# Splitting the vector engine's routing rank step in two, and reordering how the transposed score maxima are merged out of PSUM

A Trainium2 kernel in raw Bass, reviewed for correctness before it was run.

## The reference

~~~python
import numpy as np
import jax
import jax.numpy as jnp
def _softmax(x, axis=-1):
    return jax.nn.softmax(x, axis=axis)
def _gelu(x):
    return jax.nn.gelu(x, approximate=True)
def _silu(x):
    return jax.nn.silu(x)
def _sigmoid(x):
    return jax.nn.sigmoid(x)
def _layernorm(x, axis=-1, eps=1e-05):
    m = jnp.mean(x, axis=axis, keepdims=True)
    v = jnp.var(x, axis=axis, keepdims=True)
    return (x - m) / jnp.sqrt(v + eps)
def _scatter_add(tgt, idx, src, axis=0):
    return tgt.at[idx].add(src)
def _segment_sum(src, seg, n):
    return jax.ops.segment_sum(src, seg, n)
kernel_name = 'mk_seq_postln_d1_jaxref_r4_b8af93'
def setup_inputs(seed: int=0):
    np.random.seed(seed)
    _w = jnp.asarray
    def _L0_attn_setup():
        import jax, jax.numpy as jnp
        import numpy as np
        OFFSETS = sorted(set(range(0, 33)) | {48, 64, 96, 128, 192, 64, 96, 128, 192, 256, 384})
        B, N, D, H = (2, 512, 256, 16)
        HD = D // H
        def _shift(t, delta, n):
            if delta == 0:
                return t
            if delta >= n:
                return jnp.zeros_like(t)
            return jnp.pad(t[:, :, :n - delta], ((0, 0), (0, 0), (delta, 0), (0, 0)))
        key = jax.random.key(seed)
        ks = jax.random.split(key, 4)
        x = jax.random.normal(ks[0], (B, N, D), jnp.float32)
        Wqkv = jax.random.normal(ks[1], (D, 3 * D), jnp.float32) * D ** (-0.5)
        bqkv = jnp.zeros((3 * D,), jnp.float32)
        Wout = jax.random.normal(ks[2], (D, D), jnp.float32) * D ** (-0.5)
        bout = jnp.zeros((D,), jnp.float32)
        Wgate = jax.random.normal(ks[3], (D, D), jnp.float32) * D ** (-0.5)
        bgate = jnp.full((D,), 2.0, jnp.float32)
        alphas = np.linspace(0.2, 2.0, H, dtype=np.float32)
        deltas = np.log1p(np.asarray(OFFSETS, dtype=np.float32))
        pos_bias = jnp.asarray(-deltas[:, None] * alphas[None, :], jnp.float32)
        return dict(x=x, Wqkv=Wqkv, bqkv=bqkv, Wout=Wout, bout=bout, Wgate=Wgate, bgate=bgate, pos_bias=pos_bias)
    _L0_attn_in = _L0_attn_setup()
    def _L0_ffn_setup():
        import jax, jax.numpy as jnp
        import numpy as np
        B, T, C, E, K, CAP, H = (8, 512, 256, 8, 2, 1024, 1024)
        key = jax.random.key(seed)
        ks = jax.random.split(key, 6)
        s = 0.02
        return {'x': jax.random.normal(ks[0], (B, T, C), jnp.float32), 'rw1': s * jax.random.normal(ks[1], (C, H), jnp.float32), 'rb1': jnp.zeros((H,), jnp.float32), 'rw2': s * jax.random.normal(ks[2], (H, E), jnp.float32), 'rb2': jnp.zeros((E,), jnp.float32), 'ew1': s * jax.random.normal(ks[3], (E, C, H), jnp.float32), 'eb1': jnp.zeros((E, H), jnp.float32), 'ew2': s * jax.random.normal(ks[4], (E, H, C), jnp.float32), 'eb2': jnp.zeros((E, C), jnp.float32)}
    _L0_ffn_in = _L0_ffn_setup()
    _d = {'L0_attn_x': _L0_attn_in['x'], 'L0_attn_Wqkv': _L0_attn_in['Wqkv'], 'L0_attn_bqkv': _L0_attn_in['bqkv'], 'L0_attn_Wout': _L0_attn_in['Wout'], 'L0_attn_bout': _L0_attn_in['bout'], 'L0_attn_Wgate': _L0_attn_in['Wgate'], 'L0_attn_bgate': _L0_attn_in['bgate'], 'L0_attn_pos_bias': _L0_attn_in['pos_bias'], 'L0_ffn_rw1': _L0_ffn_in['rw1'], 'L0_ffn_rb1': _L0_ffn_in['rb1'], 'L0_ffn_rw2': _L0_ffn_in['rw2'], 'L0_ffn_rb2': _L0_ffn_in['rb2'], 'L0_ffn_ew1': _L0_ffn_in['ew1'], 'L0_ffn_eb1': _L0_ffn_in['eb1'], 'L0_ffn_ew2': _L0_ffn_in['ew2'], 'L0_ffn_eb2': _L0_ffn_in['eb2']}
    _x0 = _d['L0_attn_x']
    _d['L0_attn_x'] = jax.random.normal(jax.random.fold_in(jax.random.key(seed), 1), (16, 512, 256), dtype=_x0.dtype)
    del _x0
    return _d
def reference(L0_attn_x, L0_attn_Wqkv, L0_attn_bqkv, L0_attn_Wout, L0_attn_bout, L0_attn_Wgate, L0_attn_bgate, L0_attn_pos_bias, L0_ffn_rw1, L0_ffn_rb1, L0_ffn_rw2, L0_ffn_rb2, L0_ffn_ew1, L0_ffn_eb1, L0_ffn_ew2, L0_ffn_eb2):
    def _L0_attn_ref(x, Wqkv, bqkv, Wout, bout, Wgate, bgate, pos_bias):
        import jax, jax.numpy as jnp
        import numpy as np
        OFFSETS = sorted(set(range(0, 33)) | {48, 64, 96, 128, 192, 64, 96, 128, 192, 256, 384})
        B, N, D, H = (2, 512, 256, 16)
        HD = D // H
        def _shift(t, delta, n):
            if delta == 0:
                return t
            if delta >= n:
                return jnp.zeros_like(t)
            return jnp.pad(t[:, :, :n - delta], ((0, 0), (0, 0), (delta, 0), (0, 0)))
        b, n, d = x.shape
        scale = HD ** (-0.5)
        qkv = x @ Wqkv + bqkv
        q, k, v = jnp.split(qkv, 3, axis=-1)
        q = q.reshape(b, n, H, HD).transpose(0, 2, 1, 3)
        k = k.reshape(b, n, H, HD).transpose(0, 2, 1, 3)
        v = v.reshape(b, n, H, HD).transpose(0, 2, 1, 3)
        scores = jnp.stack([jnp.einsum('bhnd,bhnd->bhn', q, _shift(k, delta, n)) for delta in OFFSETS], axis=-1) * scale
        scores = scores + pos_bias.T[None, :, None, :]
        invalid = jnp.arange(n)[:, None] < jnp.asarray(OFFSETS)[None, :]
        scores = jnp.where(invalid[None, None], -jnp.inf, scores)
        alpha = jax.nn.softmax(scores, axis=-1)
        out = jnp.zeros_like(q)
        for i, delta in enumerate(OFFSETS):
            out = out + alpha[..., i:i + 1] * _shift(v, delta, n)
        flat = out.transpose(0, 2, 1, 3).reshape(b, n, d)
        gate = jax.nn.sigmoid(x @ Wgate + bgate)
        return flat * gate @ Wout + bout
    def _L0_ffn_ref(x, rw1, rb1, rw2, rb2, ew1, eb1, ew2, eb2):
        import jax, jax.numpy as jnp
        import numpy as np
        B, T, C, E, K, CAP, H = (8, 512, 256, 8, 2, 1024, 1024)
        Bx, Tx, Cx = x.shape
        N = Bx * Tx
        logits = jax.nn.relu(x @ rw1 + rb1) @ rw2 + rb2
        vals, ids = jax.lax.top_k(logits, K)
        probs = jax.nn.softmax(vals, axis=-1)
        ids_f = ids.reshape(N * K)
        probs_f = probs.reshape(N * K)
        xr = jnp.repeat(x.reshape(N, Cx), K, axis=0)
        m = jax.nn.one_hot(ids_f, E, dtype=jnp.int32)
        pos = jnp.cumsum(m, axis=0) - 1
        pos_tok = jnp.take_along_axis(pos, ids_f[:, None], axis=1)[:, 0]
        keep = (pos_tok < CAP).astype(x.dtype)
        pos_c = jnp.clip(pos_tok, 0, CAP - 1)
        disp = jnp.zeros((E, CAP, Cx), x.dtype).at[ids_f, pos_c].add(xr * keep[:, None])
        h = jax.nn.relu(jnp.einsum('enc,ech->enh', disp, ew1) + eb1[:, None, :])
        eo = jnp.einsum('enh,ehc->enc', h, ew2) + eb2[:, None, :]
        y = eo[ids_f, pos_c] * (probs_f * keep)[:, None]
        return y.reshape(Bx, Tx, K, Cx).sum(axis=2)
    x = L0_attn_x
    x = _layernorm(x + _L0_attn_ref(x, L0_attn_Wqkv, L0_attn_bqkv, L0_attn_Wout, L0_attn_bout, L0_attn_Wgate, L0_attn_bgate, L0_attn_pos_bias), axis=-1)
    x = _layernorm(x + _L0_ffn_ref(x, L0_ffn_rw1, L0_ffn_rb1, L0_ffn_rw2, L0_ffn_rb2, L0_ffn_ew1, L0_ffn_eb1, L0_ffn_ew2, L0_ffn_eb2), axis=-1)
    return x
_drawn_inputs = setup_inputs
def setup_inputs(seed=0):
    import zlib
    import numpy as np
    out = dict(_drawn_inputs(seed))
    spreads = {'L0_attn_bqkv': (0.0, 0.1),
     'L0_attn_bout': (0.0, 0.1),
     'L0_attn_bgate': (2.0, 0.6),
     'L0_ffn_rb1': (0.0, 0.1),
     'L0_ffn_rb2': (0.0, 0.1),
     'L0_ffn_eb1': (0.0, 0.422),
     'L0_ffn_eb2': (0.0, 0.1)}
    factors = {}
    for name, (base, spread) in spreads.items():
        noise = np.random.default_rng([zlib.crc32(name.encode()), seed]).standard_normal(out[name].shape)
        drawn = base * np.exp(spread * noise) if base else spread * noise
        out[name] = jnp.asarray(drawn.astype(out[name].dtype))
    for name, factor in factors.items():
        out[name] = (out[name] * factor).astype(out[name].dtype)
    return out
~~~

## The kernel before

This version passed the check below.

Parts that the change does not touch are left out, as marked.

~~~python
import concourse.bass as bass
from concourse import mybir
from contextlib import ExitStack
import struct
FP32 = mybir.dt.float32
F16 = mybir.dt.float16
U32 = mybir.dt.uint32
I32 = mybir.dt.int32
ALU = mybir.AluOpType
ACT = mybir.ActivationFunctionType
AX = mybir.AxisListType
P = 128
B, N, D, H = 16, 512, 256, 16
HD = D // H
TILES = N // P
CT = D // P
OFFSETS = sorted(set(range(0, 33)) | {48, 64, 96, 128, 192, 256, 384})
NOFF = len(OFFSETS)
NEAR = 32
FAR_STEP = 16
E, CAP, FF = 8, 1024, 1024
HT = FF // P
TOK = B * N
SLOTS = E * CAP
TAIL = 8
ROW = 2 * D + TAIL
SPARE = N
LN_EPS = 1e-5
WS = 64.0
NEG = -1e30
NEG16 = -30000.0
DROPPED = 65536.0
TWO_ONES = struct.unpack("<f", struct.pack("<I", 0x3C003C00))[0]
PAIRS = H // 2
STACK = 64
MROW = 3 * HD
KST = MROW + 1
VW = 2 * HD + 1
OW = HD + 1
FAR_PAIRS, NEAR_PAIRS = 2, TILES
UNIT_PAIRS = FAR_PAIRS + NEAR_PAIRS
BLOCK = 32
GP_BANKS, ST_BANKS = 3, 3
CLEARINGS = 8
CLEARED_IN_SETUP = 6
SLOTS_OF = {
    0: [("proj", "qk0"), ("gate", "den1"), ("gate", "inv1")], 1: [("proj", "qk1"), ("gate", "mul")], 2: [("proj", "vg0")],
    3: [("rank", "l"), ("proj", "vg1")], 4: [("outp", "t")], 5: [("rank", "c")],
    6: [("outp", "w"), ("maxp", "near0")],
    7: [("outp", "y"), ("maxp", "near1")], 8: [("maxp", "near2"), ("maxp", "near3")],
    9: [("maxp", "far0")], 10: [("maxp", "far1"), ("rout", "t"), ("split", "x")],
    11: [("maxp", "t"), ("rout", "h0"), ("rank", "s0"), ("rank", "s1")],
    12: [("rout", "h1"), ("gate0", "den0"), ("gate0", "inv0")], 13: [("rout", "h2"), ("rank", "s2"), ("rank", "s3")], 14: [("rout", "h3")], 15: [("feat", "x")],
}
AHEAD = {"split": 2, "feat": 2, "proj": 1, "maxp": 1, "gate0": 0, "gate": -1, "outp": -1, "rout": -1, "rank": -2}
LATER = {("act", "proj", "vg0"): 2, ("act", "proj", "vg1"): 2, ("act", "gate", "mul"): 2, ("act", "rank", "l"): 3,
         ("pool", "gate", "mul"): 2,
         ("dve", "outp", "y"): 3,
         ("dve", "rout", "h0"): 2, ("dve", "rout", "h1"): 2, ("dve", "rout", "h2"): 2, ("dve", "rout", "h3"): 2}
UNITS = {("feat", "x"): 2, ("proj", "qk0"): 2, ("proj", "qk1"): 2, ("proj", "vg0"): 2, ("proj", "vg1"): 2,
         ("outp", "t"): 2, ("outp", "w"): 2, ("maxp", "near0"): 2, ("maxp", "near1"): 2, ("maxp", "near2"): 2,
         ("maxp", "near3"): 2, ("maxp", "far0"): 2, ("maxp", "far1"): 2,
         ("maxp", "t"): 1,
         ("rout", "t"): 2, ("rout", "h0"): 2, ("rout", "h1"): 2, ("rout", "h2"): 2, ("rout", "h3"): 2,
         ("rank", "l"): 1, ("rank", "c"): 1}
SCORES_AT = [-1, 0, 5, 7, 10, 12]
EXP_AT = [[-1, 1, 5, 8, 11, 13], [0, 1, 5, 8, 11, 13]]
SPLIT_AT = [1, 2, 6, 9, 12, 14]
VALUES_AT = [2, 4, 7, 10, 13, 16]
EVAC_AT = [3, 5, 8, 11, 14, 16]
GATED = {"den0": (0, 2), "inv0": (0, 2), "den1": (2, 4), "inv1": (2, 4)}
GATE_STEPS = len(GATED)
FIRST_LOOP, LAST_LOOP = 2, 13
# ... lines 74 to 114 left out
GP = gp_table()
GP_PER = (GP[3, "feat", "x", 0][1] - GP[2, "feat", "x", 0][1])
# ... lines 117 to 156 left out
def build(nc, x, Wqkv, bqkv, Wout, bout, Wgate, bgate, pos_bias,
# ... lines 158 to 160 left out
    def dram(name, shape, dt):
        return nc.dram_tensor(name, shape, dt, kind="Internal").ap()
# ... lines 163 to 172 left out
    with outer:
        def keep(name, shape, dt):
            return outer.enter_context(nc.sbuf_tensor(name, shape, dt))
# ... lines 176 to 180 left out
def attention(nc, g):
    ctx = ExitStack()
    with ctx:
        def sb(name, shape, dt):
            return ctx.enter_context(nc.sbuf_tensor(name, shape, dt))
        def pb(name, shape, dt):
            return ctx.enter_context(nc.psum_tensor(name, shape, dt))
        def sem(name):
            return ctx.enter_context(nc.semaphore(name))
# ... lines 190 to 212 left out
        expert_row = sb("expert_row", [P, TILES, E], FP32)
        taken = sb("taken", [P, E], FP32)
        token_id = sb("token_id", [P, TILES], FP32)
        xin = sb("xin", [P, TILES, D], FP32)
        x16 = sb("x16", [P, 2, TILES, D], F16)
        featT = sb("featT", [P, 2, CT, N], F16)
        rows32 = sb("rows32", [P, 4, N], FP32)
        qk16 = sb("qk16", [P, 2, 4, N], F16)
        qs = [sb(f"qs{i}", [P, PAIRS, N], F16) for i in range(2)]
        ks = [sb(f"ks{i}", [P, PAIRS, N], F16) for i in range(2)]
        vg32 = sb("vg32", [P, 2, 2 * D], FP32)
        vs = sb("vs", [P, TILES, H, VW], F16)
        eg = [sb(f"eg{i}", [P, TILES * H, HD], FP32) for i in range(2)]
        m_near = sb("m_near", [P, TILES, 2, PAIRS], F16)
        m_far = sb("m_far", [P, TILES, 2, PAIRS], F16)
        m_nearT = sb("m_nearT", [H, N], F16)
        mT = sb("mT", [H, N], F16)
        p32 = sb("p32", [P, 4, 512], FP32)
        p16 = sb("p16", [P, 4, 2, 512], F16)
        v_near_flat = sb("v_near", [P, N // BLOCK * 2 * PAIRS * VW], F16)
        v_far_flat = sb("v_far", [P, FAR_STEP * 2 * 2 * (PAIRS // 2) * VW], F16)
        v_near = v_near_flat[:, :].rearrange("p (b u h c) -> p b u h c", u=2, h=PAIRS, c=VW)
        v_far = v_far_flat[:, :].rearrange("p (r u v h c) -> p r u v h c", u=2, v=2, h=PAIRS // 2, c=VW)
        o_far = sb("o_far", [P, 4, H, OW], FP32)
        o_back = sb("o_back", [P, TILES, H, OW], FP32)
        ob = sb("ob", [P, TILES, H, OW], FP32)
        og = sb("og", [P, TILES * H, HD], FP32)
        og16 = x16
# ... lines 241 to 255 left out
        chosen = sb("chosen", [P, TILES, E], F16)
        rpos = sb("rpos", [P, TILES, E], FP32)
        rover = sb("rover", [P, TILES, E], FP32)
        rprod = sb("rprod", [P, TILES, 2, E], FP32)
        rslot = sb("rslot", [P, TILES, 2], FP32)
# ... lines 261 to 267 left out
        x_loaded, cleared = sem("x_loaded"), sem("cleared")
        setup(nc, g, locals())
        sp_passed, dve_passed, pool_passed = sem("sp_passed"), sem("dve_passed"), sem("pool_passed")
        xres_loaded = sem("xres_loaded")
        xh_ready, xl_ready = sem("xh_ready"), sem("xl_ready")
        gp_full = [sem(f"gp_full{i}") for i in range(GP_BANKS)]
        gp_drained = [sem(f"gp_drained{i}") for i in range(GP_BANKS)]
        st_full = [sem(f"st_full{i}") for i in range(2)]
        pe_passed, act_passed = sem("pe_passed"), sem("act_passed")
        qk_hi, qk_split, qk_hi_stored, qk_lo_stored = sem("qk_hi"), sem("qk_split"), sem("qk_hi_stored"), sem("qk_lo_stored")
        hi_in, rest_in = [sem(f"hi_in{i}") for i in range(2)], [sem(f"rest_in{i}") for i in range(2)]
        v_hi, v_split, eg_ready = sem("v_hi"), sem("v_split"), sem("eg_ready")
        m_copied, m_stored = sem("m_copied"), sem("m_stored")
        m_in = [sem(f"m_in{i}") for i in range(2)]
        exp_ready, pv_done = sem("exp_ready"), sem("pv_done")
        plo_dve, plo_pool = sem("plo_dve"), sem("plo_pool")
        far_out, merge_hi, merged = sem("far_out"), sem("merge_hi"), sem("merged")
        v_stored, v_near_in, v_far_in = sem("v_stored"), sem("v_near_in"), sem("v_far_in")
        o_stored, o_in = sem("o_stored"), sem("o_in")
        og_step, og_ready, og_hi, og_lo = sem("og_step"), sem("og_ready"), sem("og_hi"), sem("og_lo")
        nmr_ready = sem("nmr_ready")
        xres_ready, ln_step, var_ready, veps_ready = sem("xres_ready"), sem("ln_step"), sem("var_ready"), sem("veps_ready")
        rstd_ready, y_ready = sem("rstd_ready"), sem("y_ready")
        yh_ready, yl_ready, y_stored = sem("yh_ready"), sem("yl_ready"), sem("y_stored")
        hid_lo = sem("hid_lo")
        r_step, w_step, chosen_ready = sem("r_step"), sem("w_step"), sem("chosen_ready")
        diff_ready, rexp_ready, sidx_ready = sem("diff_ready"), sem("rexp_ready"), sem("sidx_ready")
        scattered = sem("scattered")
        tables_in, mask_ready, spare_in, pad_in = sem("tables_in"), sem("mask_ready"), sem("spare_in"), sem("pad_in")
        def full(eng, n, stage, part, k):
            bank, before = gp_slot(n, stage, part, k)
            eng.wait_ge(gp_full[bank], before + 1)
            return gp[bank]
        def drained(eng, n, stage, part, k):
            bank, before = gp_slot(n, stage, part, k)
            eng.wait_ge(gp_drained[bank], before + 1)
        def gp_done(instruction, n, stage, part, k):
            instruction.then_inc(gp_drained[gp_slot(n, stage, part, k)[0]], 1)
        def feat_used_by_proj(eng, n):
# ... lines 307 to 319 left out
        def _(sync):
# ... lines 321 to 372 left out
                    store(n, w, 1, qk_lo_stored)
                sp.wait_ge(qk_lo_stored, n.at(32, 32))
                for w, dst in ((0, qs), (1, ks)):
                    for e in range(2):
                        src = qk_dram[n.par][w, e].rearrange("i (d p) t -> (i d) (p t)", p=PAIRS)
                        sync.dma_start(dst[n.par][STACK * e + HD:STACK * e + MROW, :, :].rearrange("r p t -> r (p t)"), src).then_inc(rest_in[n.par], 16)
            PLACE = ((1, 0), (0, 1))
            def store(n, w, i, stored):
                sync.dma_start(qk_dram[n.par][w, :, PLACE[w][i]].rearrange("e f t -> f e t"), qk16[:, i, 2 * w:2 * w + 2, :]).then_inc(stored, 16)
            def maxp(n, part):
                if part != "t":
                    return
                drained(sp, n, "maxp", "t", 0)
                sync.dma_start(m_dram[n.par], mT[:, :]).then_inc(m_stored, 16)
                sp.wait_ge(m_stored, n.at(16, 16))
                for e in range(2):
                    r = STACK * e + MROW
                    sync.dma_start(qs[n.par][r:r + 1, :, :], m_dram[n.par][PAIRS * e:PAIRS * (e + 1), :].unsqueeze(0)).then_inc(m_in[n.par], 16)
                move_v(n)
            def move_v(n):
                wait(sp, v_far_in, n.at(64, -64))
                wait(sp, v_near_in, n.at(32, -32))
                sp.wait_ge(v_split, n.at(TILES, TILES))
                sync.dma_start(v_dram[n.par][BLOCK:BLOCK + N, :].rearrange("(t p) c -> p t c", p=P), vs[:, :, :, :].rearrange("p t h c -> p t (h c)")).then_inc(v_stored, 16)
                sp.wait_ge(v_stored, n.at(16, 16))
                wait(sp, pv_done, n.at(UNIT_PAIRS, FAR_PAIRS - UNIT_PAIRS))
                for u in range(2):
                    for v in range(2):
                        r, h = 64 * u + BLOCK * v, 8 * u + 4 * v
                        src = v_dram[n.par][BLOCK:BLOCK + N, h * VW:(h + 4) * VW].rearrange("(a r) c -> a r c", r=FAR_STEP)
                        sync.dma_start(v_far[r:r + BLOCK, :, u, v, :, :].rearrange("a r h c -> a r (h c)"), src).then_inc(v_far_in, 16)
            def outp(n, part):
                if part == "y":
                    sp.wait_ge(y_ready, n.at(4, 4))
# ... lines 407 to 428 left out
        def _(pe):
# ... lines 430 to 531 left out
            def proj(n, part):
# ... lines 533 to 540 left out
                else:
                    for t in range(2 * int(part[2]), 2 * int(part[2]) + 2):
                        bank, is_full = unit(n, "proj", part, t % 2)
                        last = terms(lambda a, c: featT[:, a, c, P * t:P * (t + 1)], lambda b, c: wvg[:, b, c, :], bank[:, :])
                        last.then_inc(is_full, 1)
            def maxp(n, part):
                if part == "t":
                    bank, is_full = unit(n, "maxp", "t", 0)
# ... lines 549 to 582 left out
                else:
                    for gg in range(2):
# ... lines 585 to 589 left out
                        for p in range(PAIRS):
                            for r4 in range(4):
                                r = 4 * (2 * int(part[3]) + gg) + r4
                                c = 256 * gg + 32 * p
                                for e in range(2):
# ... lines 595 to 597 left out
                                    if gg == 1 and r4 == 3 and p == PAIRS - 1:
                                        last.then_inc(units[e][1], 1)
            def outp(n, part):
                if part == "t":
                    pe.wait_ge(og_hi, n.at(1, 1))
# ... lines 603 to 614 left out
            def rout(n, part):
# ... lines 616 to 620 left out
                else:
# ... lines 622 to 624 left out
                    for k in range(2):
                        ht = 2 * int(part[1]) + k
                        bank, is_full = unit(n, "rout", part, k)
                        terms(lambda a, c: wr1[:, a, c, P * ht:P * (ht + 1)], lambda b, c: featT[:, b, c, :],
                              bank[:, :]).then_inc(is_full, 1)
            def rank(n, part):
                if part == "l":
                    bank, is_full = unit(n, "rank", "l", 0)
# ... lines 633 to 653 left out
        def _(act):
# ... lines 655 to 685 left out
            PART_OF_T = {"feat": "x", "outp": "t", "rout": "t"}
# ... lines 687 to 713 left out
            def gate(n, part):
                if part == "mul":
                    act.wait_ge(og_ready, n.at(1, 1))
                    nc.scalar.copy(og16[:, 0, :, :].rearrange("q t d -> q (t d)"), og[:, :, :].rearrange("q a d -> q (a d)")).then_inc(og_hi, 1)
            def outp(n, part):
                if part == "t":
                    transposed(n, "outp", lambda: feat_used_by_proj(act, n))
# ... lines 721 to 729 left out
            def rout(n, part):
                if part == "t":
                    transposed(n, "rout", lambda: full(act, n, "outp", "w", 1))
                else:
                    for k in range(2):
# ... lines 735 to 737 left out
                        if ht == 0:
                            act.wait_ge(qk_split, n.at(4, 12) if n.i is not None else min(n.at(4, 12), 4 * B))
                        if ht == 0 and (n.i is not None or n.c > 0):
                            full(act, n.shift(-1), "rank", "l", 0)
                        nc.scalar.activation(hid16[:, 0, ht, :], bank[:, :], ACT.Relu, bias=br1[:, ht:ht + 1], scale=1.0 / WS)
                        gp_done(nc.scalar.activation(rows32[:, ht % 4, :], bank[:, :], ACT.Relu, bias=br1[:, ht:ht + 1], scale=1.0 / WS),
                                n, "rout", part, k)
            def rank(n, part):
                if part == "l":
                    act.wait_ge(diff_ready, n.at(1, 1))
# ... lines 748 to 750 left out
        def _(dve):
# ... lines 752 to 773 left out
            def proj(n, part):
                if part[:2] == "vg":
                    for t in range(2 * int(part[2]), 2 * int(part[2]) + 2):
                        bank = full(dve, n, "proj", part, t % 2)
                        wait(dve, v_split, n.at(4, t - 1))
                        wait(dve, eg_ready, n.at(4, t - 1))
                        gp_done(nc.vector.scalar_tensor_tensor(vg32[:, t % 2, :], bank[:, :], 1.0 / WS, bvg[:, :], ALU.mult, ALU.add),
                                n, "proj", part, t % 2)
            def gate(n, part):
                if part == "mul":
                    dve.wait_ge(og_step, n.at(GATE_STEPS, GATE_STEPS))
                    nc.vector.tensor_tensor(og[:, :, :], ob[:, :, :, 0:HD].rearrange("q t h d -> q (t h) d"), og[:, :, :], ALU.mult).then_inc(og_ready, 1)
                    return
                first, end = GATED[part]
                heads = slice(H * first, H * end)
                if part[:3] == "den":
# ... lines 790 to 793 left out
                    weight = ob[:, :, :, HD:OW].rearrange("q t h c -> q (t h) c")[:, heads, :]
                    nc.vector.scalar_tensor_tensor(og[:, heads, :], eg[n.par][:, heads, :], 1.0, weight.to_broadcast([P, H * (end - first), HD]),
                                                   ALU.add, ALU.mult).then_inc(og_step, 1)
                else:
                    dve.wait_ge(og_step, n.at(GATE_STEPS, list(GATED).index(part)))
                    v = og[:, heads, :].rearrange("q a d -> q (a d)")
                    nc.vector.reciprocal(v, v).then_inc(og_step, 1)
            def maxp(n, part):
                if part == "t":
                    bank = full(dve, n, "maxp", "t", 0)
                    wait(dve, m_stored, n.at(16))
                    view = bank[0:H, :].bitcast(F16)
                    nc.vector.tensor_copy(m_nearT[:, :], view[:, 0:N]).then_inc(m_copied, 1)
                    dve.wait_ge(m_copied, n.at(1, 1))
                    gp_done(nc.vector.tensor_tensor(mT[:, :].rearrange("h (a r) -> h r a", r=FAR_STEP),
                                                    view[:, N:2 * N].rearrange("h (r a) -> h r a", r=FAR_STEP),
                                                    m_nearT[:, :].rearrange("h (a r) -> h r a", r=FAR_STEP), ALU.min), n, "maxp", "t", 0)
                    return
                for e in range(2):
                    bank = full(dve, n, "maxp", part, e)
                    if part[:4] == "near":
                        gp_done(nc.vector.tensor_reduce(m_near[:, int(part[4]), e, :], bank[:, :].rearrange("q (p w) -> q p w", p=PAIRS),
                                                        AX.X, ALU.max, negate=True), n, "maxp", part, e)
                    else:
                        g2 = 2 * int(part[3])
                        gp_done(nc.vector.tensor_reduce(m_far[:, g2:g2 + 2, e, :], bank[:, :].rearrange("q (g p w) -> q g p w", g=2, p=PAIRS),
                                                        AX.X, ALU.max, negate=True), n, "maxp", part, e)
            def outp(n, part):
                if part == "w":
                    wait(dve, y_stored, n.at(16))
                    wait(dve, yh_ready, n.at(1))
                    for u in range(2):
                        bank = full(dve, n, "outp", "w", u)
                        dve.wait_ge(xres_ready, n.at(1, 1))
                        gp_done(nc.vector.scalar_tensor_tensor(y32[:, 2 * u:2 * u + 2, :], bank[:, :].rearrange("q (t d) -> q t d", t=2), 1.0 / WS,
                                                               xres[:, 2 * u:2 * u + 2, :], ALU.mult, ALU.add), n, "outp", "w", u)
                    for u in range(2):
                        drained(dve, n, "outp", "w", u)
                    for t in range(TILES):
                        nc.vector.bn_stats(stats[:, t, :], y32[:, t, :]).then_inc(ln_step, 1)
# ... lines 834 to 845 left out
            def rank(n, part):
                RS = 12
                def step(k, instruction):
                    instruction.then_inc(r_step, 1)
                    (alone if k == 2 else dve).wait_ge(r_step, n.at(RS, k))
                if part == "l":
                    bank = full(dve, n, "rank", "l", 0)
                    pairs = bank[:, 0:16 * TILES].rearrange("q (t k e) -> q t k e", t=TILES, k=2)
                    step(1, nc.vector.scalar_tensor_tensor(lg[:, :, :], pairs[:, :, 1, :], 1.0 / WS, br2[:, :, :], ALU.mult, ALU.add))
                    gp_done(nc.vector.scalar_tensor_tensor(lg[:, :, :], pairs[:, :, 0, :], 1.0 / WS, lg[:, :, :], ALU.mult, ALU.add), n, "rank", "l", 0)
                    drained(alone, n, "rank", "l", 0)
                    for t in range(TILES):
                        last = nc.vector.max(top[:, t, :], lg[:, t, :])
                    step(2, last)
                    for t in range(TILES):
                        last = nc.vector.max_index(topi[:, t, :], top[:, t, :], lg[:, t, :])
                    step(3, last)
                    step(4, nc.vector.tensor_copy(topf[:, :, :], topi[:, :, 0:2]))
                    step(5, nc.vector.tensor_tensor(onehot[:, :, :, :], expert_id[:, :].unsqueeze(1).unsqueeze(1).to_broadcast([P, TILES, 2, E]),
                                                    topf[:, :, :].unsqueeze(3).to_broadcast([P, TILES, 2, E]), ALU.is_equal))
                    nc.vector.tensor_tensor(chosen[:, :, :], onehot[:, :, 0, :], onehot[:, :, 1, :], ALU.add).then_inc(chosen_ready, 1)
                    nc.vector.tensor_tensor(rdiff[:, :], top[:, :, 1], top[:, :, 0], ALU.subtract).then_inc(diff_ready, 1)
                elif part == "c":
                    bank = full(dve, n, "rank", "c", 0)
                    dve.wait_ge(rexp_ready, n.at(1, 1))
                    nc.vector.tensor_scalar(rdiff[:, :], rexp[:, :], 1.0, None, ALU.add).then_inc(w_step, 1)
                    nc.vector.tensor_tensor(rpos[:, :, :], bank[:, 0:E * TILES].rearrange("q (t e) -> q t e", t=TILES),
                                            taken[:, :].unsqueeze(1).to_broadcast([P, TILES, E]), ALU.add).then_inc(r_step, 1)
                    dve.wait_ge(w_step, n.at(2, 1))
                    nc.vector.reciprocal(rprob[:, :, 0], rdiff[:, :]).then_inc(w_step, 1)
                    dve.wait_ge(r_step, n.at(RS, 6))
                    nc.vector.tensor_scalar(rover[:, :, :], rpos[:, :, :], float(CAP), DROPPED, ALU.is_ge, ALU.mult).then_inc(r_step, 1)
                    gp_done(nc.vector.tensor_tensor(taken[:, :], bank[:, E * TILES:E * (TILES + 1)], taken[:, :], ALU.add), n, "rank", "c", 0)
                    dve.wait_ge(w_step, n.at(2, 2))
                    nc.vector.tensor_tensor(rprob[:, :, 1], rexp[:, :], rprob[:, :, 0], ALU.mult).then_inc(rprob_ready, 1)
                    dve.wait_ge(r_step, n.at(RS, 7))
                    step(8, nc.vector.tensor_tensor(rpos[:, :, :], rpos[:, :, :], rover[:, :, :], ALU.add))
                    step(9, nc.vector.tensor_tensor(rpos[:, :, :], rpos[:, :, :], expert_row[:, :, :], ALU.add))
                    step(10, nc.vector.tensor_tensor(rprod[:, :, :, :], onehot[:, :, :, :], rpos[:, :, :].unsqueeze(2).to_broadcast([P, TILES, 2, E]), ALU.mult))
                    step(11, nc.vector.tensor_reduce(rslot[:, :, :], rprod[:, :, :, :], AX.X, ALU.add))
                    wait(dve, scattered, n.at(128))
                    nc.vector.tensor_copy(sidx[:, :, :], rslot[:, :, :])
                    nc.vector.tensor_copy(tail(y16[n.par], U32)[:, :, 0], token_id[:, :])
                    dve.wait_ge(rprob_ready, n.at(1, 1))
                    nc.vector.tensor_copy(tail(y16[n.par], FP32)[:, :, 1:3], rprob[:, :, :])
                    nc.vector.tensor_copy(tail(y16[n.par], FP32)[:, :, 3], topf[:, :, 0]).then_inc(sidx_ready, 1)
                    nc.vector.tensor_scalar(token_id[:, :], token_id[:, :], float(N), None, ALU.add).then_inc(r_step, 1)
            rprob_ready = sem("rprob_ready")
            dve.wait_ge(tables_in, 256)
# ... lines 895 to 897 left out
            nc.vector.tensor_copy(near_bias0[:, :, :, BLOCK:2 * BLOCK], near_bias[:, :, :, BLOCK:2 * BLOCK]).then_inc(mask_ready, 1)
            run_iterations(dve, "dve", head, dict(proj=proj, maxp=maxp, gate0=gate, gate=gate, outp=outp, rout=rout, rank=rank))
        @block.gpsimd
        def _(gpsimd):
            pool = Apart(gpsimd, pool_passed)
            def proj(n, part):
# ... lines 904 to 907 left out
                elif part[:2] == "vg":
                    for t in range(2 * int(part[2]), 2 * int(part[2]) + 2):
                        v = vg32[:, t % 2, 0:D].rearrange("q (h d) -> q h d", h=H)
                        pool.wait_ge(v_hi, n.at(4, t + 1))
                        nc.gpsimd.tensor_tensor(vs[:, t, :, HD + 1:VW], v, vs[:, t, :, 0:HD], ALU.subtract).then_inc(v_split, 1)
            def outp(n, part):
                if part == "t":
                    pool.wait_ge(xres_loaded, n.at(16, 16))
                    nc.gpsimd.tensor_tensor(xres[:, :, :], xres[:, :, :], g_bo, ALU.add).then_inc(xres_ready, 1)
                elif part == "w":
                    pool.wait_ge(var_ready, n.at(TILES, TILES))
                    nc.gpsimd.tensor_scalar(veps[:, :], mv[:, :, 1], LN_EPS, 0.0, ALU.add, ALU.max)
                    nc.gpsimd.tensor_scalar(nmr[:, :], mv[:, :, 0], -1.0, 0.0, ALU.mult, ALU.add).then_inc(veps_ready, 1)
                    pool.wait_ge(veps_ready, n.at(1, 1))
                    nc.gpsimd.tensor_tensor(rstd[:, :], veps[:, :], halfneg[:, :], ALU.pow).then_inc(rstd_ready, 1)
                    pool.wait_ge(rstd_ready, n.at(1, 1))
                    nc.gpsimd.tensor_tensor(nmr[:, :], nmr[:, :], rstd[:, :], ALU.mult).then_inc(nmr_ready, 1)
            def split(n, part):
                pool.wait_ge(xh_ready, n.at(1, 1))
                nc.gpsimd.tensor_tensor(x16[:, 1, :, :], xin[:, :, :], x16[:, 0, :, :], ALU.subtract).then_inc(xl_ready, 1)
            def rank(n, part):
                if part[0] == "s":
                    if part == "s0":
# ... lines 931 to 945 left out
            def head(it, k):
                if pair_at(it, k, SPLIT_AT):
                    split_weights(pool, nc.gpsimd, *pair_at(it, k, SPLIT_AT), 1, plo_pool)
            g_bo = bo[:, :].unsqueeze(1).to_broadcast([P, TILES, D])
            run_iterations(gpsimd, "pool", head, dict(split=split, proj=proj, gate=gate, outp=outp, rank=rank))
            pool.wait_ge(scattered, 128 * B)
def setup(nc, g, a):
    with ExitStack() as ctx:
        def sem(name):
            return ctx.enter_context(nc.semaphore(name))
        ident, zero_rows = g["ident"], a["y16"][0]
        near_vec, far_vec = g["near_vec"], g["far_vec"]
        flat = lambda t: t[:, :, :].rearrange("p a b -> p (a b)")
        tiles = lambda w: w.rearrange("(c p) n -> p c n", p=P)
        scratch = a["og"][:, :, :].rearrange("p a d -> p (a d)")
        pb_t = scratch[0:H, 0:NOFF]
        pb_16 = [a["mT"][:, NOFF * i:NOFF * (i + 1)] for i in range(2)]
        vec_n = [a["m_nearT"][:, 256 * i:256 * i + 96] for i in range(2)]
        vec_f = [a["m_nearT"][:, 256 * i + 128:256 * i + 192] for i in range(2)]
        qkv_s = flat(a["p32"])[:, 0:1536].rearrange("p (c n) -> p c n", c=CT)
        gate_s = flat(a["vg32"])[:, 0:512].rearrange("p (c n) -> p c n", c=CT)
        out_s = flat(a["vg32"])[:, 512:1024].rearrange("p (c n) -> p c n", c=CT)
        r1_s = flat(a["rows32"]).rearrange("p (c n) -> p c n", c=CT)
        r2_s = flat(a["y32"])[:, 0:64].rearrange("p (c n) -> p c n", c=HT)
        by_head = lambda w, e, c: qkv_s[:, c, D * w:D * (w + 1)].rearrange("f (p e d) -> f e d p", e=2, d=HD)[:, e]
        head_rows = lambda i, u, c: a["wqk"][:, i, c, P * u:P * (u + 1)].rearrange("f (d p) -> f d p", p=PAIRS)
        splits = [(by_head(u // 2, u % 2, c), head_rows(0, u, c), head_rows(1, u, c)) for u in range(4) for c in range(CT)] + [
                  (qkv_s[:, :, 2 * D:3 * D], a["wvg"][:, 0, :, 0:D], a["wvg"][:, 1, :, 0:D]),
                  (gate_s, a["wvg"][:, 0, :, D:2 * D], a["wvg"][:, 1, :, D:2 * D]),
                  (out_s, a["wout"][:, 0, :, :], a["wout"][:, 1, :, :]),
                  (r1_s, a["wr1"][:, 0, :, :], a["wr1"][:, 1, :, :]),
# ... lines 977 to 990 left out
        with nc.Block() as block:
            @block.sync
            def _(sp):
# ... lines 994 to 1005 left out
                for vec, src in ((near_vec[0], vec_n[0]), (near_vec[1], vec_n[1]), (far_vec[0], vec_f[0]), (far_vec[1], vec_f[1])):
                    sp.dma_start(vec, src.unsqueeze(1).to_broadcast([H, 32, vec.shape[2]])).then_inc(stored, 16)
                sp.wait_ge(stored, 64)
            @block.gpsimd
# ... lines 1010 to 1056 left out
            def _(dve):
# ... lines 1058 to 1064 left out
                def split(k):
                    src, h, l = splits[k]
                    dve.wait_ge(hi, k + 1)
                    nc.vector.scalar_tensor_tensor(l, src, WS, h, ALU.mult, ALU.subtract).then_inc(lo, 1)
                for k in range(11):
                    split(k)
# ... lines 1071 to 1082 left out
def experts(nc, g):
    ROWS = 512
    GROUPS = CAP // ROWS
    RT = ROWS // P
    with ExitStack() as ctx:
        def sb(name, shape, dt):
            return ctx.enter_context(nc.sbuf_tensor(name, shape, dt))
        def sem(name):
            return ctx.enter_context(nc.semaphore(name))
# ... lines 1092 to 1106 left out
        tr = [ctx.enter_context(nc.psum_tensor(f"tr{i}", [P, 512], FP32)) for i in range(2)]
        up = [ctx.enter_context(nc.psum_tensor(f"up{i}", [P, 512], FP32)) for i in range(4)]
        dn = [ctx.enter_context(nc.psum_tensor(f"dn{i}", [P, 512], FP32)) for i in range(2)]
# ... lines 1110 to 1138 left out
        with nc.Block() as block:
            @block.sync
            def _(sp):
# ... lines 1142 to 1147 left out
                def load_rows(e, gr):
                    wait(sp, tr_full[1], e.at(2, gr - 1))
                    wait(sp, w_ready, e.at(2, gr - 1))
                    wait(sp, place_ready, e.at(2, gr - 1))
                    sp.dma_start(rows[:, gr, :, :].bitcast(U32), disp[bass.ds(e.at(CAP, gr * ROWS), ROWS), :].rearrange("(p t) d -> p t d", p=P)).then_inc(rows_in[gr], 16)
                load_rows(Batch(None, 0), 0)
                load_w1(Batch(None, 0))
# ... lines 1155 to 1164 left out
            def _(gpsimd):
                pool = Apart(gpsimd, pool_passed)
                def places(e, gr):
                    pool.wait_ge(rows_in[gr], e.at(16, 16))
                    wait(pool, y_added[gr], e.at(16 * RT))
                    nc.gpsimd.tensor_copy(place[:, gr, :], tail(rows[:, gr, :, :], U32)[:, :, 0]).then_inc(place_ready, 1)
                def add(e, gr):
                    if gr == 0:
                        for i in range(2):
# ... lines 1174 to 1176 left out
                    for t in range(RT):
                        nc.gpsimd.indirect_dma_start(out=xln[:, :], out_offset=bass.IndirectOffsetOnAxis(ap=place[:, gr, t:t + 1], axis=0),
                                                     in_=y[:, gr, t, :], in_offset=None, bounds_check=TOK + SPARE - 1, oob_is_err=True,
                                                     compute_op=ALU.add).then_inc(y_added[gr], 16)
                def step(e, gr):
                    places(e, gr)
# ... lines 1183 to 1270 left out
            def _(dve):
                def split_w1(e):
                    dve.wait_ge(w1_hi, e.at(1, 1))
                    nc.vector.scalar_tensor_tensor(w1[e.par][:, 1, :, :], w1s[:, :, :], WS, w1[e.par][:, 0, :, :], ALU.mult, ALU.subtract).then_inc(w1_lo, 1)
                def split_w2(e):
                    dve.wait_ge(w2_hi, e.at(1, 1))
                    nc.vector.scalar_tensor_tensor(w2[e.par][:, 1, :, :], w2s[:, :, :], WS, w2[e.par][:, 0, :, :], ALU.mult, ALU.subtract).then_inc(w2_lo, 1)
                def weights(e, gr):
                    dve.wait_ge(rows_in[gr], e.at(16, 16))
# ... lines 1280 to 1284 left out
                    nc.vector.tensor_tensor(first[:, gr, :], first[:, gr, :], kept[:, :, 1], ALU.mult)
                    nc.vector.tensor_tensor(second[:, gr, :], second[:, gr, :], kept[:, :, 2], ALU.mult).then_inc(w_part, 1)
                    dve.wait_ge(w_part, e.at(4, 2 * gr + 2))
                    nc.vector.tensor_tensor(weight[:, gr, :], first[:, gr, :], second[:, gr, :], ALU.add).then_inc(w_ready, 1)
                def down_evacuation(e, gr):
                    for u in range(2):
                        dve.wait_ge(dn_full, e.at(4, 2 * gr + u + 1))
                        wait(dve, y_added[gr], e.at(16 * RT))
                        nc.vector.scalar_tensor_tensor(y[:, gr, 2 * u:2 * u + 2, :], dn[u][:, :].rearrange("p (t d) -> p t d", t=2), 1.0 / WS,
                                                       b2[:, bass.ds(e.at(1), 1), :].to_broadcast([P, 2, D]), ALU.mult, ALU.add).then_inc(dn_drained, 1)
                    dve.wait_ge(dn_drained, e.at(4, 2 * gr + 2))
                    dve.wait_ge(w_ready, e.at(2, gr + 1))
# ... lines 1297 to 1316 left out
def combine(nc, g):
    BUFS = B
    with ExitStack() as ctx:
        def sb(name, shape, dt):
            return ctx.enter_context(nc.sbuf_tensor(name, shape, dt))
        def sem(name):
            return ctx.enter_context(nc.semaphore(name))
# ... lines 1324 to 1334 left out
        with nc.Block() as block:
# ... lines 1336 to 1355 left out
            def _(pool):
                nc.gpsimd.memset(halfneg[:, :], -0.5).then_inc(half_ready, 1)
                pool.wait_ge(half_ready, 1)
                for n in range(B):
                    b = n % BUFS
                    pool.wait_ge(c_var, TILES * (n + 1))
                    if n >= BUFS:
                        pool.wait_ge(c_done, TILES * (n - BUFS + 1))
                    nc.gpsimd.tensor_scalar(veps[:, b, :], mv[:, b, :, 1], LN_EPS, 0.0, ALU.add, ALU.max).then_inc(c_veps, 1)
                    nc.gpsimd.tensor_scalar(nmr[:, b, :], mv[:, b, :, 0], -1.0, 0.0, ALU.mult, ALU.add).then_inc(c_veps, 1)
                    pool.wait_ge(c_veps, 2 * n + 2)
                    nc.gpsimd.tensor_tensor(rstd[:, b, :], veps[:, b, :], halfneg[:, :], ALU.pow).then_inc(c_rstd, 1)
                    pool.wait_ge(c_rstd, n + 1)
                    nc.gpsimd.tensor_tensor(nmr[:, b, :], nmr[:, b, :], rstd[:, b, :], ALU.mult).then_inc(c_nmr, 1)
            @block.vector
            def _(dve):
# ... lines 1372 to 1389 left out
_INS = ["x", "Wqkv", "bqkv", "Wout", "bout", "Wgate", "bgate", "pos_bias"]
_FFN = ["rw1", "rb1", "rw2", "rb2", "ew1", "eb1", "ew2", "eb2"]
_NAMES = [f"L0_attn_{n}" for n in _INS] + [f"L0_ffn_{n}" for n in _FFN]
def kernel(**inputs):
# ... lines 1394 to 1399 left out
    for name in _NAMES:
        a = _np.ascontiguousarray(inputs[name])
        arrays[f"in_{name}"] = a
        args.append(nc.dram_tensor(f"in_{name}", a.shape, _mybir.dt.from_np(a.dtype), kind="ExternalInput").ap())
    args.append(nc.dram_tensor("out_0", (B, N, D), FP32, kind="ExternalOutput").ap())
# ... lines 1405 to 1408 left out
~~~

## The change

The vector engine should release PSUM banks sooner and stop stalling on the scalar engine. The rank step after the counting matmul now only reads its bank and updates `taken`. The work that needs `rexp` moves to a new part `d` behind the output projection's evacuation. For the score maxima, both halves of the bank are copied out contiguously, into `m_farT` and `mT`. The bank is then released, and the strided minimum runs from SBUF in place on `mT`, with a new semaphore `m_ready` to start the store.

~~~diff
--- before.py
+++ after.py
@@ -45,9 +45,9 @@
 CLEARED_IN_SETUP = 6
 SLOTS_OF = {
     0: [("proj", "qk0"), ("gate", "den1"), ("gate", "inv1")], 1: [("proj", "qk1"), ("gate", "mul")], 2: [("proj", "vg0")],
     3: [("rank", "l"), ("proj", "vg1")], 4: [("outp", "t")], 5: [("rank", "c")],
-    6: [("outp", "w"), ("maxp", "near0")],
+    6: [("outp", "w"), ("rank", "d"), ("maxp", "near0")],
     7: [("outp", "y"), ("maxp", "near1")], 8: [("maxp", "near2"), ("maxp", "near3")],
     9: [("maxp", "far0")], 10: [("maxp", "far1"), ("rout", "t"), ("split", "x")],
     11: [("maxp", "t"), ("rout", "h0"), ("rank", "s0"), ("rank", "s1")],
     12: [("rout", "h1"), ("gate0", "den0"), ("gate0", "inv0")], 13: [("rout", "h2"), ("rank", "s2"), ("rank", "s3")], 14: [("rout", "h3")], 15: [("feat", "x")],
@@ -224,9 +224,9 @@
         vs = sb("vs", [P, TILES, H, VW], F16)
         eg = [sb(f"eg{i}", [P, TILES * H, HD], FP32) for i in range(2)]
         m_near = sb("m_near", [P, TILES, 2, PAIRS], F16)
         m_far = sb("m_far", [P, TILES, 2, PAIRS], F16)
-        m_nearT = sb("m_nearT", [H, N], F16)
+        m_farT = sb("m_farT", [H, N], F16)
         mT = sb("mT", [H, N], F16)
         p32 = sb("p32", [P, 4, 512], FP32)
         p16 = sb("p16", [P, 4, 2, 512], F16)
         v_near_flat = sb("v_near", [P, N // BLOCK * 2 * PAIRS * VW], F16)
@@ -276,9 +276,9 @@
         pe_passed, act_passed = sem("pe_passed"), sem("act_passed")
         qk_hi, qk_split, qk_hi_stored, qk_lo_stored = sem("qk_hi"), sem("qk_split"), sem("qk_hi_stored"), sem("qk_lo_stored")
         hi_in, rest_in = [sem(f"hi_in{i}") for i in range(2)], [sem(f"rest_in{i}") for i in range(2)]
         v_hi, v_split, eg_ready = sem("v_hi"), sem("v_split"), sem("eg_ready")
-        m_copied, m_stored = sem("m_copied"), sem("m_stored")
+        m_copied, m_ready, m_stored = sem("m_copied"), sem("m_ready"), sem("m_stored")
         m_in = [sem(f"m_in{i}") for i in range(2)]
         exp_ready, pv_done = sem("exp_ready"), sem("pv_done")
         plo_dve, plo_pool = sem("plo_dve"), sem("plo_pool")
         far_out, merge_hi, merged = sem("far_out"), sem("merge_hi"), sem("merged")
@@ -381,9 +381,9 @@
                 sync.dma_start(qk_dram[n.par][w, :, PLACE[w][i]].rearrange("e f t -> f e t"), qk16[:, i, 2 * w:2 * w + 2, :]).then_inc(stored, 16)
             def maxp(n, part):
                 if part != "t":
                     return
-                drained(sp, n, "maxp", "t", 0)
+                sp.wait_ge(m_ready, n.at(1, 1))
                 sync.dma_start(m_dram[n.par], mT[:, :]).then_inc(m_stored, 16)
                 sp.wait_ge(m_stored, n.at(16, 16))
                 for e in range(2):
                     r = STACK * e + MROW
@@ -802,13 +802,14 @@
                 if part == "t":
                     bank = full(dve, n, "maxp", "t", 0)
                     wait(dve, m_stored, n.at(16))
                     view = bank[0:H, :].bitcast(F16)
-                    nc.vector.tensor_copy(m_nearT[:, :], view[:, 0:N]).then_inc(m_copied, 1)
+                    nc.vector.tensor_copy(m_farT[:, :], view[:, N:2 * N]).then_inc(m_copied, 1)
+                    gp_done(nc.vector.tensor_copy(mT[:, :], view[:, 0:N]), n, "maxp", "t", 0)
                     dve.wait_ge(m_copied, n.at(1, 1))
-                    gp_done(nc.vector.tensor_tensor(mT[:, :].rearrange("h (a r) -> h r a", r=FAR_STEP),
-                                                    view[:, N:2 * N].rearrange("h (r a) -> h r a", r=FAR_STEP),
-                                                    m_nearT[:, :].rearrange("h (a r) -> h r a", r=FAR_STEP), ALU.min), n, "maxp", "t", 0)
+                    drained(dve, n, "maxp", "t", 0)
+                    by_class = mT[:, :].rearrange("h (a r) -> h r a", r=FAR_STEP)
+                    nc.vector.tensor_tensor(by_class, by_class, m_farT[:, :].rearrange("h (r a) -> h r a", r=FAR_STEP), ALU.min).then_inc(m_ready, 1)
                     return
                 for e in range(2):
                     bank = full(dve, n, "maxp", part, e)
                     if part[:4] == "near":
@@ -866,17 +867,18 @@
                     nc.vector.tensor_tensor(chosen[:, :, :], onehot[:, :, 0, :], onehot[:, :, 1, :], ALU.add).then_inc(chosen_ready, 1)
                     nc.vector.tensor_tensor(rdiff[:, :], top[:, :, 1], top[:, :, 0], ALU.subtract).then_inc(diff_ready, 1)
                 elif part == "c":
                     bank = full(dve, n, "rank", "c", 0)
+                    nc.vector.tensor_tensor(rpos[:, :, :], bank[:, 0:E * TILES].rearrange("q (t e) -> q t e", t=TILES),
+                                            taken[:, :].unsqueeze(1).to_broadcast([P, TILES, E]), ALU.add).then_inc(r_step, 1)
+                    gp_done(nc.vector.tensor_tensor(taken[:, :], bank[:, E * TILES:E * (TILES + 1)], taken[:, :], ALU.add), n, "rank", "c", 0)
+                elif part == "d":
                     dve.wait_ge(rexp_ready, n.at(1, 1))
                     nc.vector.tensor_scalar(rdiff[:, :], rexp[:, :], 1.0, None, ALU.add).then_inc(w_step, 1)
-                    nc.vector.tensor_tensor(rpos[:, :, :], bank[:, 0:E * TILES].rearrange("q (t e) -> q t e", t=TILES),
-                                            taken[:, :].unsqueeze(1).to_broadcast([P, TILES, E]), ALU.add).then_inc(r_step, 1)
+                    dve.wait_ge(r_step, n.at(RS, 6))
+                    nc.vector.tensor_scalar(rover[:, :, :], rpos[:, :, :], float(CAP), DROPPED, ALU.is_ge, ALU.mult).then_inc(r_step, 1)
                     dve.wait_ge(w_step, n.at(2, 1))
                     nc.vector.reciprocal(rprob[:, :, 0], rdiff[:, :]).then_inc(w_step, 1)
-                    dve.wait_ge(r_step, n.at(RS, 6))
-                    nc.vector.tensor_scalar(rover[:, :, :], rpos[:, :, :], float(CAP), DROPPED, ALU.is_ge, ALU.mult).then_inc(r_step, 1)
-                    gp_done(nc.vector.tensor_tensor(taken[:, :], bank[:, E * TILES:E * (TILES + 1)], taken[:, :], ALU.add), n, "rank", "c", 0)
                     dve.wait_ge(w_step, n.at(2, 2))
                     nc.vector.tensor_tensor(rprob[:, :, 1], rexp[:, :], rprob[:, :, 0], ALU.mult).then_inc(rprob_ready, 1)
                     dve.wait_ge(r_step, n.at(RS, 7))
                     step(8, nc.vector.tensor_tensor(rpos[:, :, :], rpos[:, :, :], rover[:, :, :], ALU.add))
@@ -959,10 +961,10 @@
         tiles = lambda w: w.rearrange("(c p) n -> p c n", p=P)
         scratch = a["og"][:, :, :].rearrange("p a d -> p (a d)")
         pb_t = scratch[0:H, 0:NOFF]
         pb_16 = [a["mT"][:, NOFF * i:NOFF * (i + 1)] for i in range(2)]
-        vec_n = [a["m_nearT"][:, 256 * i:256 * i + 96] for i in range(2)]
-        vec_f = [a["m_nearT"][:, 256 * i + 128:256 * i + 192] for i in range(2)]
+        vec_n = [a["m_farT"][:, 256 * i:256 * i + 96] for i in range(2)]
+        vec_f = [a["m_farT"][:, 256 * i + 128:256 * i + 192] for i in range(2)]
         qkv_s = flat(a["p32"])[:, 0:1536].rearrange("p (c n) -> p c n", c=CT)
         gate_s = flat(a["vg32"])[:, 0:512].rearrange("p (c n) -> p c n", c=CT)
         out_s = flat(a["vg32"])[:, 512:1024].rearrange("p (c n) -> p c n", c=CT)
         r1_s = flat(a["rows32"]).rearrange("p (c n) -> p c n", c=CT)
~~~

## The check

The check is the build for the chip, then a run in the instruction-level simulator with its race detector on. The run must end, and the outputs must be finite and agree with the reference within bounds. The ways it can end:

A. it passes
B. a data race: two accesses to the same memory (SBUF, PSUM or DRAM) that nothing orders, a PSUM bank conflict among them
C. a semaphore race: a wait that different increments can meet, or an increment or clear that is not ordered with a wait and can change what the wait sees
D. deadlock or hang: instructions wait on each other for ever, whether the build finds the cycle, the simulator stops, or the run times out
E. NaN or inf turns up in an output or on the way
F. wrong values: finite, but they differ from the reference by more than the check allows
G. a read of memory that was never written or still holds another tile's data, or an access out of bounds
H. the build refuses the kernel: no space, an operand or instruction that the hardware rules do not allow, or a check of the builder such as low-precision accumulation
I. the chip stops the program with an error

## The review, before the run

**`taken` in rank `c`.** This place deserves the least trust. The first instruction reads `taken` into `rpos`. The next one, inside `gp_done`, overwrites `taken`. The old code had `dve.wait_ge(r_step, n.at(RS, 6))` between them and the new code has nothing.

This is a write after a read on one in-order engine, not a read after a write. The passing version already does the same with `token_id`. There, `tensor_copy(tail(...)[:, :, 0], token_id)` is followed by the in-place add with no wait on that copy. The second instruction does not read `rpos`, so no fresh result is consumed. The next read of `taken` is one iteration later, behind many waits, including `r_step` 7, whose increment follows the write.

**Bank release.** In `c` and in `maxp` `t`, two DVE instructions read the bank and only the second carries `gp_done`. Letting a later increment cover earlier instructions of the same engine is already relied on:
- ACT reads the bank for `hid16` without an increment, then for `rows32` with `gp_done`.
- `sidx_ready` sits only on the last of several copies.
- `step(2, last)` covers four `max` instructions.

**`maxp` `t`.** `wait(dve, m_stored, n.at(16))` stands before both copies, so the previous store has finished reading `mT`. The previous minimum has also finished reading `m_farT`, through `m_ready`, then the SP store, then `m_stored`. The minimum waits for `m_copied` and for `drained(dve, ...)`, so both of its inputs have landed. A later use of that bank cannot satisfy the `drained` wait early, because PE refills the bank only after this drain. SP waits `m_ready` at n+1, and there is one increment per trip.

**Layout.** Position `a*16 + r` of `mT` takes the minimum of near `a*16 + r` and far `r*32 + a`, as before. The output and first input are the same access pattern, so the in-place update is element by element. The bank viewed as F16 has 1024 columns, so `N:2 * N` fits. Both SBUF inputs start at partition 0.

**`r_step`, RS = 12.** Part `l` gives 5 and `c` gives the sixth. Part `d` gives 7 (`rover`), then 8, 9, 10 and 11, then 12 (`token_id`). The waits for 6 and 7 fit. `w_step` still rises by two and `rprob_ready`, `sidx_ready` by one.

**Data carried from `c` to `d`.** Only `rpos` crosses, and `d` waits for `r_step` 6 before reading it. Between them comes `outp` `w`, whose visible code uses `y32`, `xres` and `stats`, not the rank buffers. `rdiff` is overwritten only after `rexp_ready`, so ACT has read it. The next `l` comes later in DVE order.

**`y16` tail.** `d` works on n = it-2 and `outp` on it-1, so the parities differ. `wait(dve, scattered, n.at(128))` still guards earlier scatters. The consumers on Pool are `s0` to `s3`, in slots 11 and 13, after slot 6.

**Deadlock.** The `rexp_ready` wait moves later in DVE order, and `c` drains without it. `outp` `w` waits on PE, Pool, ACT (`yh_ready`) and earlier stores, and nothing visible there needs a result of `d`. Bank order is kept because `d` has no entry in `UNITS`. The units still add to 39 per iteration, a multiple of the three banks. Parts without units, such as `("gate", "den1")`, already exist.

**Other engines seeing `d`.** ACT tests for `l` and Pool for `s`. PE begins with `l` and already receives `s0` to `s3`, so a catch-all branch for `c` is unlikely.

**Build.** `m_farT` has the size of `m_nearT`, and the visible setup aliases are renamed. One more semaphore comes out of the 256 on the core, of which some are reserved. Waits before `max` and `max_index` still use `alone`. Numerics are unchanged.

What remains is hidden code: a stray `m_nearT`, or an ordering that leaned on the old early `rexp_ready` wait.

A 88%, B 5%, C 1%, D 2%, E 0.5%, F 1.5%, G 0.5%, H 1%, I 0.5%.

Forecast: A.

## The result

The version failed with a data race.

~~~text
RaceCondition: Single-core race (core 0)
WRITE(taken) without proper synchronization with prior op READ(taken) which is DVE instruction #258, but this WRITE is only synchronized with DVE instructions through #256.
Prior Instruction I-13706 : DVE TensorTensor wait:S[gp_full2]>=R[DVE_tmp_13703] out=[dt.float32@rpos_set:[[32, 128], [1, 32]]] in=[dt.float32@gp2_set:[[512, 128], [1, 32]], dt.float32@taken_set:[[8, 128], [0, 4], [1, 8]]] op=AluOpType.add  update:S[r_step]++1
Current Instruction I-13707 : DVE TensorTensor out=[dt.float32@taken_set:[[8, 128], [1, 8]]] in=[dt.float32@gp2_set+32:[[512, 128], [1, 8]], dt.float32@taken_set:[[8, 128], [1, 8]]] op=AluOpType.add  update:S[gp_drained2]++1
~~~

## The repair

A later version passed the same check. Against the failing version:

~~~diff
--- before.py
+++ after.py
@@ -40,21 +40,21 @@
 FAR_PAIRS, NEAR_PAIRS = 2, TILES
 UNIT_PAIRS = FAR_PAIRS + NEAR_PAIRS
 BLOCK = 32
 GP_BANKS, ST_BANKS = 3, 3
 CLEARINGS = 8
 CLEARED_IN_SETUP = 6
 SLOTS_OF = {
     0: [("proj", "qk0"), ("gate", "den1"), ("gate", "inv1")], 1: [("proj", "qk1"), ("gate", "mul")], 2: [("proj", "vg0")],
     3: [("rank", "l"), ("proj", "vg1")], 4: [("outp", "t")], 5: [("rank", "c")],
-    6: [("outp", "w"), ("rank", "d"), ("maxp", "near0")],
+    6: [("outp", "w"), ("maxp", "near0")],
     7: [("outp", "y"), ("maxp", "near1")], 8: [("maxp", "near2"), ("maxp", "near3")],
-    9: [("maxp", "far0")], 10: [("maxp", "far1"), ("rout", "t"), ("split", "x")],
+    9: [("maxp", "far0"), ("rank", "d")], 10: [("maxp", "far1"), ("rout", "t"), ("split", "x")],
     11: [("maxp", "t"), ("rout", "h0"), ("rank", "s0"), ("rank", "s1")],
     12: [("rout", "h1"), ("gate0", "den0"), ("gate0", "inv0")], 13: [("rout", "h2"), ("rank", "s2"), ("rank", "s3")], 14: [("rout", "h3")], 15: [("feat", "x")],
 }
 AHEAD = {"split": 2, "feat": 2, "proj": 1, "maxp": 1, "gate0": 0, "gate": -1, "outp": -1, "rout": -1, "rank": -2}
 LATER = {("act", "proj", "vg0"): 2, ("act", "proj", "vg1"): 2, ("act", "gate", "mul"): 2, ("act", "rank", "l"): 3,
          ("pool", "gate", "mul"): 2,
          ("dve", "outp", "y"): 3,
          ("dve", "rout", "h0"): 2, ("dve", "rout", "h1"): 2, ("dve", "rout", "h2"): 2, ("dve", "rout", "h3"): 2}
 UNITS = {("feat", "x"): 2, ("proj", "qk0"): 2, ("proj", "qk1"): 2, ("proj", "vg0"): 2, ("proj", "vg1"): 2,
@@ -864,18 +864,19 @@
                     step(4, nc.vector.tensor_copy(topf[:, :, :], topi[:, :, 0:2]))
                     step(5, nc.vector.tensor_tensor(onehot[:, :, :, :], expert_id[:, :].unsqueeze(1).unsqueeze(1).to_broadcast([P, TILES, 2, E]),
                                                     topf[:, :, :].unsqueeze(3).to_broadcast([P, TILES, 2, E]), ALU.is_equal))
                     nc.vector.tensor_tensor(chosen[:, :, :], onehot[:, :, 0, :], onehot[:, :, 1, :], ALU.add).then_inc(chosen_ready, 1)
                     nc.vector.tensor_tensor(rdiff[:, :], top[:, :, 1], top[:, :, 0], ALU.subtract).then_inc(diff_ready, 1)
                 elif part == "c":
                     bank = full(dve, n, "rank", "c", 0)
                     nc.vector.tensor_tensor(rpos[:, :, :], bank[:, 0:E * TILES].rearrange("q (t e) -> q t e", t=TILES),
                                             taken[:, :].unsqueeze(1).to_broadcast([P, TILES, E]), ALU.add).then_inc(r_step, 1)
+                    dve.wait_ge(r_step, n.at(RS, 6))
                     gp_done(nc.vector.tensor_tensor(taken[:, :], bank[:, E * TILES:E * (TILES + 1)], taken[:, :], ALU.add), n, "rank", "c", 0)
                 elif part == "d":
                     dve.wait_ge(rexp_ready, n.at(1, 1))
                     nc.vector.tensor_scalar(rdiff[:, :], rexp[:, :], 1.0, None, ALU.add).then_inc(w_step, 1)
                     dve.wait_ge(r_step, n.at(RS, 6))
                     nc.vector.tensor_scalar(rover[:, :, :], rpos[:, :, :], float(CAP), DROPPED, ALU.is_ge, ALU.mult).then_inc(r_step, 1)
                     dve.wait_ge(w_step, n.at(2, 1))
                     nc.vector.reciprocal(rprob[:, :, 0], rdiff[:, :]).then_inc(w_step, 1)
                     dve.wait_ge(w_step, n.at(2, 2))
~~~

## Which parts matter

Each of these was run through the same check:

- only the part of the repair at lines 49 to 51 (from `6: [("outp", "w"), ("rank", "d"), ("maxp", "near0")],`) of the failing version: failed with a data race, as before
- only the part of the repair at lines 873 to 873 (from `gp_done(nc.vector.tensor_tensor(taken[:, :], bank[:, E * TILES:E * (TI`) of the failing version: passed the check

## Why

The fault is in rank part `c` on the vector engine. Two instructions follow each other there with no wait between them.

The first adds `taken`, broadcast over the tiles, to the counts in the bank. It writes `rpos` and ends in `ALU.add).then_inc(r_step, 1)`. The second is `gp_done(nc.vector.tensor_tensor(taken[:, :], bank[:, E * TILES:E * (TILES + 1)], taken[:, :], ALU.add), n, "rank", "c", 0)`, which overwrites `taken` in place. This is a write after a read on one tensor by one engine.

The tool message shows exactly this pair:
- I-13706 reads `taken_set` over `[[8, 128], [0, 4], [1, 8]]`, waits on `gp_full2` and increments `r_step`.
- I-13707, the next instruction number, writes `taken_set`. Its line carries no wait and increments `gp_drained2`.
- The read is DVE instruction #258, and the write is "only synchronized with DVE instructions through #256".

So the checker does not count program order on the vector engine as ordering this write behind that read.

Before the change, the two instructions stood apart. The order was the `rpos` add, then the `w_step` wait and the reciprocal, then `dve.wait_ge(r_step, n.at(RS, 6))`, then `rover`, then the `taken` update. That wait let `rover` read a finished `rpos`. It also proved that the instruction reading `taken` had completed. The change carried the wait into part `d` together with `rover`, and left the `taken` update in part `c`. The second job of the wait was lost.

The repair puts `dve.wait_ge(r_step, n.at(RS, 6))` back between the two instructions. The count is tight. Part `l` gives five increments per trip through `step(1` to `step(5`, and the `rpos` add gives the sixth. The value 6 for a trip therefore cannot be reached before the instruction that reads `taken` has completed. This orders the accesses and does not merely quiet the checker. The similar wait left in `d` is then already satisfied when it is reached.

The runs of parts settle the share of each change. The wait alone passed. Moving `("rank", "d")` from slot 6 to slot 9 alone failed with a data race, as before. The move is thus neither needed nor enough for this check. It changes when `d` runs, while the two racing instructions both sit in `c`.

The other edits of the failing version do not fail this check by themselves: `m_farT`, the in-place minimum on `mT`, `m_ready`, and the split into `c` and `d` as such. All of them remain in the version that passed with the wait alone.

The evidence does not settle why the synchronized point is #256, nor which instruction #257 is. It also does not show why the older pair on `token_id` is accepted: a copy that reads it, then a wait on the earlier increment of `rprob_ready`, then two more copies, then the in-place add, with no wait on the reading copy. The distance between those two may matter. That was not run.

## On a chip

Nothing shown settles whether a chip would be harmed. The Trainium skill, "VectorE: DVE Perf Modes", says the gap between two vector instructions is no data-visibility fence and that an instruction which is not held starts earlier, but its measured stale data are reads after writes, not a write after a read as here. If the write did overtake the read, some of `rpos`, and so the expert slots, would be computed from an already advanced `taken`.

## The review in hindsight

The review put its finger on the right two instructions, named them as deserving the least trust, and saw that the old wait between them was gone. It then closed the suspicion with "This is a write after a read on one in-order engine, not a read after a write." It assumed without proof that issue order is enough for that kind of hazard.

The support offered was `token_id`, which passed, but with no wait on its reading copy either. Between the copy that reads `token_id` and the add that overwrites it stand a wait on `rprob_ready` and two further copies. Between the read and the write of `taken` stands nothing. That difference can be counted in the printed code.

Asking which semaphore proves the read finished would have shown the gap before any run: `r_step` at 6 does, and the `taken` update no longer waits for it. The rank code otherwise waits on the vector engine's own increments at nearly every dependent step.

The B chance of 5% was too low for a removed wait whose replacement could not be named. The checks on layout, counts and bank order were not contradicted by the runs.

## What to carry to other kernels

When a wait is moved along with the instruction it visibly serves, list every later access that also stood behind it, writes after reads included, and name what orders each one now. In this check, program order on the vector engine did not order a write behind the directly preceding read of the same tensor; a wait on the reader's own increment did. Before leaning on a precedent elsewhere in the kernel, compare the waits between its two accesses with those of the new pair, and ask which of them proves the first access complete.
